# A change to a kernel

A Trainium2 kernel in raw Bass. Each change is traced through the code before it is run; then its result is given, and at the end why.

## The inputs

From the reference program:

~~~python
kernel_name = 'mk_audio_tower_d2_tok_audfeat512_r4_1dc763'
~~~

The reference program's inputs, by name, type and shape:

~~~text
x: float32 [64, 256, 64]
L0_tok_weight: float32 [128, 192]
L0_tok_bias: float32 [1, 128]
L0_attn_W_v: float32 [128, 128]
L0_attn_W_theta: float32 [128, 128]
L0_ffn_Wq: float32 [1024, 128]
L0_ffn_bq: float32 [1024]
L0_ffn_keys: float32 [8, 2, 128, 64]
L0_ffn_w_down_embed: float32 [16384, 128]
L0_ffn_w_up_embed: float32 [16384, 128]
L1_attn_Wq: float32 [128, 512]
L1_attn_Wk: float32 [128, 512]
L1_attn_Wv: float32 [128, 512]
L1_attn_Wo: float32 [512, 128]
L1_attn_bo: float32 [128]
L1_ffn_attn_w: float32 [128, 1]
L1_ffn_attn_b: float32 [1]
L1_ffn_gate_w: float32 [128, 8]
L1_ffn_gate_b: float32 [8]
L1_ffn_w1: float32 [8, 128, 512]
L1_ffn_b1: float32 [8, 512]
L1_ffn_w2: float32 [8, 512, 128]
L1_ffn_b2: float32 [8, 128]
~~~

## The kernel

This version passes the check below. Parts that the changes do not touch are left out, as marked.

~~~python
from contextlib import ExitStack
import concourse.bass as bass
from concourse import mybir
F32 = mybir.dt.float32
BF16 = mybir.dt.bfloat16
I32 = mybir.dt.int32
U32 = mybir.dt.uint32
ALU = mybir.AluOpType
ACT = mybir.ActivationFunctionType
AX = mybir.AxisListType
B, FRAMES, FEAT = 64, 256, 64
CTX = 3
N = 85
D = 128
KIN = CTX * FEAT // 2
HEADS, EXP, TOPK = 8, 128, 8
ROW = 2 * D
LH, LD = 8, 64
E, HID = 8, 512
HB = HID // D
LN_EPS = 1e-5
CLIP = 1e-3
DEN_EPS = 1e-9
NB = 3
GROUPS = B // NB
REST = B - GROUPS * NB
GT = NB * N
UNITS = 4
UR = HEADS * TOPK // UNITS
QSUM = 384
MAGIC = 0x5F3759DF
NEWTON = 3
EO = 4
USES = 3 * E
def tower(nc, xg, xl, tok_w, tok_b, wv_t, wth_t, pq_w, pq_b, pkeys, table, aq, ak, av, ao, abo,
          pool_w, pool_b, gate_w, gate_b, w1, b1, w2, b2, out, out_last):
    ctx = ExitStack()
    with ctx:
        def sb(name, shape, dt=F32):
            return ctx.enter_context(nc.sbuf_tensor(name, shape, dt))
        def bank(name):
            return ctx.enter_context(nc.psum_tensor(name, [128, 512], F32))
        def sem(name):
            return ctx.enter_context(nc.semaphore(name))
# ... lines 45 to 146 left out
        S = [bank("bank_s0"), bank("bank_s1")]
        U = bank("bank_u")
        Q = bank("bank_q")
        G = [bank("bank_l0"), bank("bank_l1")]
        X = [bank("bank_x0"), bank("bank_x1")]
# ... lines 152 to 217 left out
        l_h3 = sem("l_h3")
# ... lines 219 to 238 left out
        stored = sem("stored")
        carried = sem("carried")
        EARLY = 5 * 16
        LATE = 14 * 16
        NCONST = 11
        def expert_uses():
            uses = []
            for e in range(E):
                uses += [("hidden", e, 0)] + ([("out", e - 1, 0)] if e else []) + [("hidden", e, 1)]
            return uses + [("out", E - 1, 0)]
        uses = expert_uses()
        assert len(uses) == USES
        place = {use: i for i, use in enumerate(uses)}
        def uses_between(lo, hi):
            return list(enumerate(uses))[place["hidden", lo, 0]:place["hidden", hi, 0] if hi < E else USES]
        def first(v):
            return isinstance(v, int) and v <= 0
        def batches(g):
            return 0 if first(g) else g * NB - (NB - REST)
        def moves(g):
            return 0 if first(g) else g * 64 - 48
        class Chain:
            def __init__(self, eng, s, turn, per, short=None):
                short = per if short is None else short
                self.eng, self.s, self.n = eng, s, 0
                self.per = short if first(turn) else per
                self.base = 0 if first(turn) else turn * per - (per - short)
            def did(self, ins):
                ins.then_inc(self.s, 1)
                self.n += 1
            def wait(self, back=0):
                self.eng.wait_ge(self.s, self.base + (self.n - back))
            def end(self):
                assert self.n == self.per, (self.s, self.n, self.per)
        def run_steps(eng, step):
            def nb(g):
                return REST if g == 0 else NB if 0 < g <= GROUPS else 0
            for s in range(3):
                step(s, nb(s + 1), nb(s), nb(s - 1), nb(s - 2))
            for s in range(3, GROUPS):
                step(s, NB, NB, NB, NB)
            for s in range(GROUPS, GROUPS + 3):
                step(s, nb(s + 1), nb(s), nb(s - 1), nb(s - 2))
        block = ctx.enter_context(nc.Block())
        @block.sync
        def _(sp):
            def load_x(g, nb):
                if nb == NB:
                    sp.dma_start(x_s[:].rearrange("p c n -> p (c n)"), xg[bass.ds((g - 1) * KIN, KIN), :]).then_inc(x_in, 16)
                else:
                    sp.dma_start(x_s[:, :, 0:nb * N], xl.rearrange("p (c n) -> p c n", c=2)).then_inc(x_in, 16)
            def pack(g, nb):
                sp.wait_ge(a_h1, g + 1)
                sp.sem_inc(carried)
                if not first(g):
                    sp.wait_ge(t_kept, g * 2 - 1)
                    sp.sem_inc(carried)
                pieces = [(0, 0, N, 1, 0)]
                if nb == NB:
                    a = 128 - N
                    pieces = [(0, 0, N, 0, 0), (1, 0, a, 0, N), (1, a, N - a, 1, 0), (2, 0, N, 1, N - a)]
                for b, r, n, j, p in pieces:
                    sp.dma_start(h1p[p:p + n, j, :], h1[r:r + n, b, :]).then_inc(packed, 16)
            def unpack(g, j, nb):
                sp.wait_ge(t_h2, 2 * g + j)
                a = 128 - N
                if nb == REST:
                    pieces = [(0, 0, N, 0)]
                elif j == 0:
                    pieces = [(0, 0, N, 0), (1, 0, a, N)]
                else:
                    pieces = [(1, a, N - a, 0), (2, 0, N, N - a)]
                for b, r, n, p in pieces:
                    sp.dma_start(h2[r:r + n, b, :], h2p[p:p + n, j, :]).then_inc(unpacked, 16)
            def store(g, nb):
                sp.wait_ge(m_acc, g * E + E)
                sp.sem_inc(carried)
                if nb == NB:
                    sp.dma_start(out[bass.ds((g - 1) * D, D), :], acc[:].rearrange("p b n -> p (b n)")).then_inc(stored, 16)
                else:
                    sp.dma_start(out_last, acc[:, 0, :]).then_inc(stored, 16)
            load_x(0, REST)
            for dst, src in ((tok_ws[:], tok_w), (tok_bs[:], tok_b)):
                sp.dma_start(dst, src).then_inc(tokens_loaded, 16)
            for dst, src in ((ring[:, 0, 0:4, :], pq_w), (ring[:, 0, 4:8, :], pkeys)):
                sp.dma_start(dst.rearrange("p a b -> p (a b)"), src).then_inc(loaded, 16)
            sp.dma_start(ring[:, 1, 0, 0:HEADS], pq_b).then_inc(loaded, 16)
            for dst, src in ((wv_s[:], wv_t), (wth_s[:], wth_t)):
                sp.dma_start(dst, src).then_inc(loaded, 16)
            pack(0, REST)
            sp.wait_ge(setup_cb, 2)
            sp.dma_start(cb3[1:2, :], cbp[:, 0, :]).then_inc(split_moved, 16)
            sp.dma_start(cb3[2:3, :], cbp[:, 1, :]).then_inc(split_moved, 16)
            for dst, src in ((aq_s[:], aq), (ak_s[:], ak), (av_s[:], av), (ao_s[:].rearrange("p a b -> p (a b)"), ao),
                             (abo_s[:], abo), (pool_ws[:], pool_w), (pool_bs[:], pool_b), (gate_ws[:], gate_w),
                             (gate_bs[:], gate_b), (w1_s[:].rearrange("p e h -> p (e h)"), w1),
                             (w2_s[:].rearrange("p e m d -> p (e m d)"), w2),
                             (b1_s[:].rearrange("p e m -> p (e m)"), b1), (b2_s[:], b2)):
                sp.dma_start(dst, src).then_inc(late_loaded, 16)
            def step(s, nxt, cur, att, moe):
                if nxt:
                    sp.wait_ge(a_tok, s + 1)
                    sp.sem_inc(carried)
                    load_x(s + 1, nxt)
                if att:
                    unpack(s - 1, 1, att)
                if nxt:
                    pack(s + 1, nxt)
                if moe:
                    store(s - 2, moe)
                if cur == NB:
                    sp.wait_ge(l_h3, s)
                    sp.sem_inc(carried)
                    unpack(s, 0, cur)
            run_steps(sp, step)
            sp.wait_ge(stored, (GROUPS + 1) * 16)
        @block.gpsimd
        def _(pool):
            pool.memset(ident[:], 0.0).then_inc(pool_order, 1)
            pool.memset(ones[:], 1.0).then_inc(consts, 1)
            pool.memset(mean_col[:], 1.0 / N).then_inc(consts, 1)
            pool.memset(causal[:], 1.0).then_inc(pool_order, 1)
            pool.memset(own_batch[:], 1.0).then_inc(pool_order, 1)
            pool.memset(ones3[:], 0.0).then_inc(pool_order, 1)
            pool.wait_ge(pool_order, 4)
            pool.affine_select(out=ident[:], in_=ident[:], compare_op=ALU.not_equal, fill=1.0, base=0,
                               pattern=[[-1, 128]], channel_multiplier=1).then_inc(consts, 1)
            pool.affine_select(out=causal[:], in_=causal[:], compare_op=ALU.is_ge, fill=0.0, base=0,
                               pattern=[[1, N]], channel_multiplier=-1).then_inc(consts, 1)
            pool.affine_select(out=own_batch[:], in_=own_batch[:], compare_op=ALU.is_equal, fill=0.0, base=0,
                               pattern=[[1, NB], [0, E]], channel_multiplier=-1).then_inc(consts, 1)
            pool.affine_select(out=ones3[:], in_=ones3[:], compare_op=ALU.is_ge, fill=1.0, base=-3,
                               pattern=[[0, 128]], channel_multiplier=1).then_inc(consts, 1)
            pool.iota(iota8[:], pattern=[[1, 8]], base=0, channel_multiplier=0,
                      allow_small_or_imprecise_dtypes=True).then_inc(consts, 1)
            pool.memset(vx[:, :, :, LD:LD + 1], 1.0).then_inc(consts, 1)
            pool.memset(h1p[:], 0.0).then_inc(consts, 1)
            pool.memset(halves[:], 0.0).then_inc(pool_order, 1)
            pool.wait_ge(pool_order, 5)
            pool.memset(halves[0:LD, 0:1], 1.0).then_inc(consts, 1)
            pool.memset(halves[LD:D, 1:2], 1.0).then_inc(consts, 1)
            def gather(t, j, rows, first):
                pool.wait_ge(t_idx, t + 1)
                for u in range(UNITS):
                    if not first:
                        pool.wait_ge(u_sum, (t - 1) * UNITS + (u + 1))
                    pool.sem_inc(carried)
                    for k in range(UR):
                        c = u * UR + k
                        pool.indirect_dma_start(
                            ring[0:rows, u, k, :], None, table,
                            bass.IndirectOffsetOnAxis(ap=idx[0:rows, j, c:c + 1], axis=0)).then_inc(gathered[u], 16)
            gather(0, 1, N, True)
            for g in range(1, GROUPS + 1):
                gather(g * 2 - 1, 0, 128, False)
                gather(g * 2, 1, 128, False)
        @block.tensor
        def _(pe):
# ... lines 397 to 426 left out
            def a_out(g, nb):
# ... lines 428 to 432 left out
                ins.then_inc(a_out_ps, 1)
            def t_turn(t, rows):
                pe.wait_ge(t_q, t + 1)
                pe.transpose(qtp[:, 0:rows], q_s[0:rows, :], ident[0:rows, 0:rows]).then_inc(t_qt_ps, 1)
            def t_scores(t, rows):
                pe.wait_ge(t_qt, t + 1)
                for c in range(4):
                    if c >= 2:
                        pe.wait_ge(t_sc, t * 4 + (c - 1))
                    cols = slice(c * 512, c * 512 + 512)
                    mm(S[c % 2][0:rows, :], qt_s[:, 0:rows], ck[:, cols], start=True, stop=False)
                    mm(S[c % 2][0:rows, :], ones3[:, 0:rows], cb3[:, cols], start=False, stop=True).then_inc(t_sc_ps, 1)
            def unit_sum(t, u, rows):
                pe.wait_ge(u_up, t * UNITS + (u + 1))
                if u == 0 and not first(t):
                    pe.wait_ge(t_red, t)
                for c in range(UR // 4):
                    ins = mm(U[0:rows, :], ident[0:rows, 0:rows], ring[0:rows, u, 4 * c:4 * c + 4, D:ROW],
                             start=(u == 0 and c == 0), stop=(u == UNITS - 1 and c == UR // 4 - 1))
                ins.then_inc(u_sum, 1)
            def l_turn(g, nb):
                pe.wait_ge(l_z2, g + 1)
                if not first(g):
                    pe.wait_ge(r_gb, g)
                for b in range(nb):
                    ins = pe.transpose(G[0][:, b * N:b * N + N], z2[:, b, :], ident[0:N, 0:N])
                ins.then_inc(l_z2t_ps, 1)
            def l_queries(g, nb, bs):
                for b in bs:
                    if b == 0:
                        pe.wait_ge(l_z2t, g + 1)
                    if b == 2:
                        pe.wait_ge(l_qs, batches(g) + 1)
                    if b < nb:
                        mm(G[(b + 1) % 2][0:N, :], z2t[:, b * N:b * N + N], aq_s[:], start=True, stop=True).then_inc(l_q_ps, 1)
            def l_keys(g, nb, half):
                n = nb * N
                if nb == NB or half == 1:
                    pe.wait_ge(l_qs, batches(g) + (2 + half if nb == NB else 1))
                for m in range(2):
                    w = ak_s[:, (2 * half + m) * D:(2 * half + m + 1) * D]
                    ins = mm(G[half][:, m * n:m * n + n], w, z2t[:, 0:n], start=True, stop=True)
                ins.then_inc(l_k_ps, 1)
            def l_values(g, nb):
                for b in range(nb):
                    if b < 2:
                        pe.wait_ge(l_k, g * 2 + (b + 1))
                    else:
                        pe.wait_ge(l_v, batches(g) + 1)
                    mm(G[b % 2][0:N, :], z2t[:, b * N:b * N + N], av_s[:], start=True, stop=True).then_inc(l_v_ps, 1)
            def l_queries_turn(g, nb):
                for b in range(nb):
                    if b == 0:
# ... lines 486 to 494 left out
                    ins.then_inc(l_qt_ps, 1)
            def l_scores(g, nb, b):
                for odd in range(2):
                    if b:
                        pe.wait_ge(l_a, 2 * batches(g) + (2 * b - 1 + odd))
                    elif nb == NB:
                        pe.wait_ge(l_qt, batches(g) + (2 + odd))
                    else:
                        pe.wait_ge(l_v, batches(g) + 1)
                        pe.wait_ge(l_qt, batches(g) + 1)
                    if b:
                        pe.wait_ge(l_qt, batches(g) + (b + 1))
                    elif not odd:
                        pe.wait_ge(l_qt, batches(g) + nb)
                        for bb in range(nb):
                            for m in range(HB):
                                mm(G[0][0:N, QSUM + bb * LH + 2 * m:QSUM + bb * LH + 2 * m + 2], qt[:, bb, m, :], halves[:],
                                   start=True, stop=True)
                    r = slice(odd * LD, odd * LD + LD)
                    for m in range(HB):
                        ins = mm(G[odd][0:N, m * N:m * N + N], kt[r, m, b * N:b * N + N], qt[r, b, m, :],
                                 start=True, stop=True)
                    ins.then_inc(l_s_ps, 1)
            def l_weighted(g, b):
                for odd in range(2):
                    pe.wait_ge(l_s, 2 * batches(g) + (2 * b + 1 + odd))
                    for m in range(HB):
                        ins = mm(G[odd][0:N, m * (LD + 1):(m + 1) * (LD + 1)], sm[:, odd, m, :], vx[:, b, 2 * m + odd, :],
                                 start=True, stop=True)
                    ins.then_inc(l_a_ps, 1)
            def l_out(g, nb):
                for b in range(nb):
                    if b < 2:
                        pe.wait_ge(l_a, 2 * batches(g) + (2 * nb - 1 + (b if nb == NB else 1)))
                    else:
                        pe.wait_ge(l_at, batches(g) + 1)
                    for m in range(HB):
                        ins = pe.transpose(G[b % 2][:, m * N:m * N + N],
                                           at_s[:, b, 2 * m:2 * m + 2, :].rearrange("p a d -> p (a d)"), ident[0:N, 0:N])
                    ins.then_inc(l_at_ps, 1)
                for b in range(nb):
                    pe.wait_ge(l_at, batches(g) + (max(b, 1) + 1 if nb == NB else 1))
                    o = G[1][0:N, b * D:b * D + D]
                    for m in range(HB):
                        mm(o, att[:, b, m, :], ao_s[:, m, :], start=(m == 0), stop=False)
                    ins = mm(o, ones[0:1, 0:N], abo_s[:], start=False, stop=True)
                ins.then_inc(l_o_ps, 1)
            def l_turn_out(g, nb):
                pe.wait_ge(l_z3, g + 1)
                for b in range(nb):
                    pe.transpose(G[0][:, b * N:b * N + N], z3[:, b, :], ident[0:N, 0:N])
                for b in range(nb):
                    ins = pe.transpose(G[1][:, b * N:b * N + N], h3[:, b, :], ident[0:N, 0:N])
                ins.then_inc(l_z3t_ps, 1)
            def route(g, nb):
                n = nb * N
                pe.wait_ge(l_z3t, g + 1)
                mm(G[0][0:1, 0:n], pool_ws[:], z3t[:, 0:nb, :].rearrange("p b n -> p (b n)"), start=True, stop=True).then_inc(r_sc_ps, 1)
                pe.wait_ge(l_h3t, g + 1)
                pe.wait_ge(r_aw, g + 1)
                mm(G[1][:, 0:n], ones[0:1, :], pw[:, 0:nb, :].rearrange("p b n -> p (b n)"), start=True, stop=True).then_inc(r_aw_ps, 1)
                pe.wait_ge(r_pool, g + 1)
                mm(G[0][0:nb, 256:256 + E], pooled[:, 0:nb], gate_ws[:], start=True, stop=False)
                mm(G[0][0:nb, 256:256 + E], ones[0:1, 0:nb], gate_bs[:], start=False, stop=True).then_inc(r_gate_ps, 1)
            def spread_gates(g, nb):
                pe.wait_ge(r_gd, g + 1)
                mm(G[0][:, 320:320 + nb * E], ones[0:nb, :], gd[0:nb, 0:nb, :].rearrange("p b e -> p (b e)"), start=True, stop=True).then_inc(r_gb_ps, 1)
            def experts(g, nb, lo, hi):
                n = nb * N
                x = z3t[:, 0:nb, :].rearrange("p b n -> p (b n)")
                for i, (what, e, half) in uses_between(lo, hi):
                    if not (first(g) and i < 2):
                        pe.wait_ge(x_out, g * USES + (i - 1))
                    if what == "hidden":
                        if i == 0:
                            pe.wait_ge(l_z3t, g + 1)
                        for m in range(2):
                            k = 2 * half + m
                            ins = mm(X[i % 2][:, m * n:m * n + n], w1_s[:, e, k * D:(k + 1) * D], x, start=True, stop=True)
                    else:
                        pe.wait_ge(x_out, g * USES + (place["hidden", e, 1] + 1))
                        for m in range(HB):
                            ins = mm(X[i % 2][:, 0:n], w2_s[:, e, m, :], ht[:, e % 2, m, 0:n], start=(m == 0), stop=(m == HB - 1))
                    ins.then_inc(x_ps, 1)
# ... lines 579 to 607 left out
            pe.wait_ge(setup_dve, 4)
            def step(s, nxt, cur, att, moe):
                t0 = s * 2 - 1
                rows = 128 if cur == NB else N
# ... lines 612 to 640 left out
                if cur == NB:
                    unit_sum(t0, 2, 128)
                if nxt:
                    a_values(s + 1, nxt)
                    a_kv_of(s + 1, nxt)
                    a_out(s + 1, nxt)
                if att:
                    l_keys(s - 1, att, 1)
                    l_values(s - 1, att)
                    l_queries_turn(s - 1, att)
                if att:
                    l_scores(s - 1, att, 0)
                if nxt:
                    t_turn(t0 + 2, 128)
                if att:
                    l_weighted(s - 1, 0)
                if nxt:
                    t_scores(t0 + 2, 128)
                if att == NB:
                    l_scores(s - 1, att, 1)
                if cur == NB:
                    unit_sum(t0, 3, 128)
                if att == NB:
                    l_weighted(s - 1, 1)
                    l_scores(s - 1, att, 2)
                if moe:
                    experts(s - 2, moe, 5, 6)
                if att == NB:
                    l_weighted(s - 1, 2)
                if cur:
                    unit_sum(t0 + 1, 0, rows)
                if moe:
                    experts(s - 2, moe, 6, 7)
                if att:
                    l_out(s - 1, att)
                if moe:
                    experts(s - 2, moe, 7, E)
                if cur:
                    unit_sum(t0 + 1, 1, rows)
                if att:
                    l_turn_out(s - 1, att)
                if cur:
                    unit_sum(t0 + 1, 2, rows)
                if att:
                    route(s - 1, att)
                    experts(s - 1, att, 0, 1)
                if cur:
                    unit_sum(t0 + 1, 3, rows)
            run_steps(pe, step)
        @block.scalar
        def _(act):
            def copy(o, i, scale=1.0):
                return act.activation(o, i, ACT.Copy, scale=scale)
            def a_rows(g, nb):
                act.wait_ge(a_tok, g + 1)
                copy(h0[:, 0:nb, :].rearrange("p b d -> p (b d)"), S[0][0:N, 0:nb * D]).then_inc(a_h0, 1)
            def a_gram_of(g, nb):
                act.wait_ge(a_gram_ps, g + 1)
                copy(gram[:, 0:nb, :].rearrange("p b d -> p (b d)"), S[0][:, 0:nb * D])
                copy(zmean[:, 0:nb], S[1][:, NB * N:NB * N + nb])
                copy(z0t[:, 0:nb, :].rearrange("p b n -> p (b n)"), S[1][:, 0:nb * N]).then_inc(a_gram, 1)
            def a_kv_of(g, nb):
                act.wait_ge(a_gv_ps, g + 1)
                copy(rmean[:, 0:nb, :].rearrange("p b d -> p (b d)"), S[1][0:1, 0:nb * D])
                copy(gv[:, 0:nb, :].rearrange("p b d -> p (b d)"), S[0][:, 0:nb * D]).then_inc(a_gv, 1)
                act.wait_ge(a_kv_ps, g + 1)
                copy(kv[:, 0:nb, :].rearrange("p b d -> p (b d)"), S[0][:, 0:nb * D],
                     scale=1.0 / (N * float(D) ** 0.5)).then_inc(a_kv, 1)
            def t_turn(t, j, rows):
                act.wait_ge(t_q, t + 1)
                act.wait_ge(t_qt_ps, t + 1)
                copy(qt_s[:, 0:rows], qtp[:, 0:rows]).then_inc(t_qt, 1)
                copy(qrep[0:rows, j, :], q_s[0:rows, :]).then_inc(t_qrep, 1)
            def t_keep(t, j, rows):
                if not isinstance(t, int) or t >= 2:
                    act.wait_ge(t_h2, t - 1)
                copy(hres[0:rows, j, :], h1p[0:rows, j, :]).then_inc(t_kept, 1)
            def t_scores(t, rows):
                if not first(t):
                    act.wait_ge(t_idx, t)
                for c in range(4):
                    act.wait_ge(t_sc_ps, t * 4 + (c + 1))
                    copy(sc[0:rows, 4 * c:4 * c + 4, :].rearrange("p a b -> p (a b)"), S[c % 2][0:rows, :]).then_inc(t_sc, 1)
            def t_soft(t, rows):
                act.wait_ge(t_es, t + 1)
                act.activation(es[0:rows, :, :], es[0:rows, :, :], ACT.Exp).then_inc(t_ee, 1)
            def unit_gelu(t, u, rows):
                act.wait_ge(u_arg, t * UNITS + (u + 1))
                act.activation(th[0:rows, :], xu[0:rows, :], ACT.Gelu_apprx_tanh).then_inc(u_th, 1)
            def unit_scale(t, u, rows):
                act.wait_ge(u_v, t * UNITS + (u + 1))
                for k in range(UR):
                    up = ring[0:rows, u, k, D:ROW]
                    ins = act.activation(up, up, ACT.Copy, scale=vu[0:rows, u, k:k + 1])
                ins.then_inc(u_up, 1)
            def l_turn(g, nb):
                n = nb * N
                act.wait_ge(l_z2t_ps, g + 1)
                copy(z2t[:, 0:n], G[0][:, 0:n]).then_inc(l_z2t, 1)
            def l_keys(g, nb, half):
                n = nb * N
                act.wait_ge(l_k_ps, g * 2 + (half + 1))
                act.activation(kt[:, 2 * half:2 * half + 2, 0:n],
                               G[half][:, 0:2 * n].rearrange("p (m n) -> p m n", m=2), ACT.Exp).then_inc(l_k, 1)
            def l_queries(g, nb):
                for b in range(nb):
                    act.wait_ge(l_qs, batches(g) + (b + 1))
                    act.activation(qe[:, b, :, :], qe[:, b, :, :], ACT.Exp).then_inc(l_qe, 1)
            def l_values(g, nb):
                for b in range(nb):
                    act.wait_ge(l_v_ps, batches(g) + (b + 1))
                    copy(vx[:, b, :, 0:LD], G[b % 2][0:N, :].rearrange("p (h d) -> p h d", h=LH)).then_inc(l_v, 1)
                for b in range(nb):
                    act.wait_ge(l_qt_ps, batches(g) + (b + 1))
                    copy(qt[:, b, :, :].rearrange("p m n -> p (m n)"), G[(b + 1) % 2][:, 0:HB * N]).then_inc(l_qt, 1)
            def l_out(g, nb):
                for b in range(nb):
                    act.wait_ge(l_at_ps, batches(g) + (b + 1))
                    copy(att[:, b, :, :].rearrange("p m n -> p (m n)"), G[b % 2][:, 0:HB * N]).then_inc(l_at, 1)
            def l_turn_out(g, nb):
                act.wait_ge(l_z3t_ps, g + 1)
                copy(z3t[:, 0:nb, :].rearrange("p b n -> p (b n)"), G[0][:, 0:nb * N]).then_inc(l_z3t, 1)
            def l_residual(g, nb):
                if not first(g):
                    act.wait_ge(m_acc, g * E - (E - 1))
                copy(h3t[:, 0:nb, :].rearrange("p b n -> p (b n)"), G[1][:, 0:nb * N]).then_inc(l_h3t, 1)
            def pool_soft(g, nb):
                act.wait_ge(r_sub, g + 1)
                act.activation(pw[:, 0:nb, :], pw[:, 0:nb, :], ACT.Exp).then_inc(r_exp, 1)
            def gate_soft(g, nb):
                act.wait_ge(r_gsub, g + 1)
                act.activation(gl[0:nb, 1, :], gl[0:nb, 0, :], ACT.Exp).then_inc(r_gexp, 1)
            def spread_gates(g, nb):
                act.wait_ge(r_gb_ps, g + 1)
                copy(gb[:, 0:nb, :].rearrange("p b e -> p (b e)"), G[0][:, 320:320 + nb * E]).then_inc(r_gb, 1)
            def experts(g, nb, lo, hi):
                n = nb * N
                for i, (what, e, half) in uses_between(lo, hi):
                    act.wait_ge(x_ps, g * USES + (i + 1))
                    if what == "hidden":
                        for m in range(2):
                            k = 2 * half + m
                            ins = act.activation(ht[:, e % 2, k, 0:n], X[i % 2][:, m * n:m * n + n], ACT.Gelu,
                                                 bias=b1_s[:, e, k:k + 1])
                    else:
                        if not (first(g) and e < EO):
                            act.wait_ge(m_acc, g * E + (e - EO + 1))
                        ins = act.activation(eo[:, e % EO, 0:nb, :].rearrange("p b n -> p (b n)"), X[i % 2][:, 0:n],
                                             ACT.Gelu, bias=b2_s[:, e:e + 1])
                    ins.then_inc(x_out, 1)
# ... lines 791 to 801 left out
            t_soft(0, N)
            def step(s, nxt, cur, att, moe):
                t0 = s * 2 - 1
                rows = 128 if cur == NB else N
# ... lines 806 to 837 left out
                if att:
                    l_keys(s - 1, att, 0)
                if nxt:
                    a_kv_of(s + 1, nxt)
                if att:
                    l_queries(s - 1, att)
                    l_keys(s - 1, att, 1)
                if cur:
                    unit_gelu(t0 + 1, 0, rows)
                if att:
                    l_values(s - 1, att)
                if cur == NB:
                    unit_scale(t0, 3, 128)
                if nxt:
                    t_turn(t0 + 2, 0, 128)
                    t_scores(t0 + 2, 128)
                if cur:
                    unit_gelu(t0 + 1, 1, rows)
                    unit_scale(t0 + 1, 0, rows)
                if moe:
                    experts(s - 2, moe, 5, 6)
                    experts(s - 2, moe, 6, 7)
                if att:
                    l_out(s - 1, att)
                if nxt:
                    t_keep(t0 + 2, 0, 128)
                if cur:
                    unit_scale(t0 + 1, 1, rows)
                if cur:
                    unit_gelu(t0 + 1, 2, rows)
                if moe:
                    experts(s - 2, moe, 7, E)
                if nxt:
                    t_soft(t0 + 2, 128)
                if cur:
                    unit_scale(t0 + 1, 2, rows)
                if att:
                    l_turn_out(s - 1, att)
                    l_residual(s - 1, att)
                if cur:
                    unit_gelu(t0 + 1, 3, rows)
                if att:
                    pool_soft(s - 1, att)
                if cur:
                    unit_scale(t0 + 1, 3, rows)
                if att:
                    gate_soft(s - 1, att)
                    experts(s - 1, att, 0, 1)
            run_steps(act, step)
        A_SHORT, L_SHORT = 14, 39
        A_STEPS, T_STEPS, L_STEPS, R_STEPS = 18, 76, 55, 13
        @block.vector
        def _(dve):
            tt, ts, stt = dve.tensor_tensor, dve.tensor_scalar, dve.scalar_tensor_tensor
            def rsqrt(sets):
                sets = [(ch, mv, w[:, 0, 0:nb], w[:, 1, 0:nb], w[:, 2, 0:nb], w[:, 3, 0:nb].bitcast(U32))
                        for ch, mv, w, nb in sets]
                for ch, mv, v, y, a, bits in sets:
                    ch.wait()
                    ch.did(ts(v, mv, LN_EPS, None, ALU.add))
                for ch, mv, v, y, a, bits in sets:
                    ch.wait()
                    ch.did(ts(bits, v.bitcast(U32), 1, None, ALU.logical_shift_right))
                for ch, mv, v, y, a, bits in sets:
                    ch.wait()
                    ch.did(ts(y.bitcast(I32), bits.bitcast(I32), -1.0, float(MAGIC), ALU.mult, ALU.add))
                for _ in range(NEWTON):
                    for ch, mv, v, y, a, bits in sets:
                        ch.wait()
                        ch.did(tt(a, y, y, ALU.mult))
                    for ch, mv, v, y, a, bits in sets:
                        ch.wait()
                        ch.did(stt(a, a, -0.5, v, ALU.mult, ALU.mult))
                    for ch, mv, v, y, a, bits in sets:
                        ch.wait()
                        ch.did(stt(y, a, 1.5, y, ALU.add, ALU.mult))
            def normalise(sets):
                for ch, src, dst, st, mv, w, nb, done in sets:
                    for b in range(nb):
                        ch.did(dve.bn_stats(st[:, b, :], src[:, b, :]))
                for ch, src, dst, st, mv, w, nb, done in sets:
                    ch.wait()
                dve.sem_inc(carried)
                for ch, src, dst, st, mv, w, nb, done in sets:
                    for b in range(nb):
                        ch.did(dve.bn_aggr(mv[:, b, :], st[:, b, :]))
                rsqrt([(ch, mv[:, 0:nb, 1], w, nb) for ch, src, dst, st, mv, w, nb, done in sets])
                for ch, src, dst, st, mv, w, nb, done in sets:
                    ch.wait()
                    for b in range(nb):
# ... lines 928 to 944 left out
            def a_rows(g, nb):
                dve.wait_ge(a_h0, g + 1)
                return Chain(dve, a_dve, g, A_STEPS, A_SHORT), h0, z0, st0, mv0, nw0, nb, a_z0
            def l_rows(g, nb):
                dve.wait_ge(unpacked, moves(g) + (64 if nb == NB else 16))
                return Chain(dve, l_dve, g, L_STEPS, L_SHORT), h2, z2, st2, mv2, nw2, nb, l_z2
            def a_add(g, nb):
# ... lines 952 to 954 left out
                tt(h1[:, 0:nb, :].rearrange("p b d -> p (b d)"), S[1][0:N, 0:nb * D],
                   h0[:, 0:nb, :].rearrange("p b d -> p (b d)"), ALU.add).then_inc(a_h1, 1)
            def t_normalise(t, g, j, rows, nb=NB):
                r = slice(0, rows)
                ch = Chain(dve, t_dve, t, T_STEPS)
# ... lines 960 to 970 left out
                return ch
            def t_best(t, rows, ch, lo, hi):
                r = slice(0, rows)
                for c in range(lo, hi):
                    dve.wait_ge(t_sc, t * 4 + (c + 1))
                    dve.sem_inc(carried)
                    for i in range(4 * c, 4 * c + 4):
                        ch.did(dve.max(s8[r, i, :], sc[r, i, :]))
                    if c > lo:
                        ch.wait(4)
                        dve.sem_inc(carried)
                        for i in range(4 * c - 4, 4 * c):
                            dve.max_index(i8[r, i, :], s8[r, i, :], sc[r, i, :]).then_inc(t_dve, 1)
                            ch.n += 1
                ch.wait()
                dve.sem_inc(carried)
                for i in range(4 * hi - 4, 4 * hi):
                    ch.did(dve.max_index(i8[r, i, :], s8[r, i, :], sc[r, i, :]))
            def t_pairs(t, rows, ch):
                r = slice(0, rows)
                ch.wait()
# ... lines 992 to 1005 left out
                return ch
            def t_decode(t, j, rows, ch):
                r = slice(0, rows)
                ch.wait()
# ... lines 1010 to 1020 left out
                stt(idx[r, j, :], iab[r, 0, :], float(EXP), iab[r, 1, :], ALU.mult, ALU.add).then_inc(t_idx, 1)
            def t_share(t, j, rows, ch):
                r = slice(0, rows)
                dve.wait_ge(t_ee, t + 1)
                ch.did(dve.tensor_reduce(den[r, 0, :], es[r], AX.X, ALU.add))
                ch.wait()
                ch.did(dve.reciprocal(den[r, 1, :], den[r, 0, :]))
                ch.wait()
                ch.did(tt(smh[r, j, :].rearrange("p (h k) -> p h k", h=HEADS), es[r],
                          den[r, 1, :].unsqueeze(2).to_broadcast([rows, HEADS, TOPK]), ALU.mult))
                ch.wait()
                ch.end()
            def unit_dots(t, j, u, rows, latest=None):
                r = slice(0, rows)
                dve.wait_ge(gathered[u], t * (UR * 16) + UR * 16)
                if latest is not None:
                    dve.wait_ge(t_qrep, latest + 1)
                dve.sem_inc(carried)
                for k in range(UR):
                    w = ring[r, u, k, 0:D]
                    ins = dve.tensor_tensor_reduce(w, w, qrep[r, j, :], 1.0, 0.0, ALU.mult, ALU.add, xu[r, k:k + 1])
                ins.then_inc(u_arg, 1)
            def unit_share(t, j, u, rows):
                r = slice(0, rows)
                dve.wait_ge(u_th, t * UNITS + (u + 1))
                tt(vu[r, u, :], th[r], smh[r, j, u * UR:u * UR + UR], ALU.mult).then_inc(u_v, 1)
            def end_tile(t, g, j, rows):
                r = slice(0, rows)
                dve.wait_ge(u_sum, t * UNITS + UNITS)
                dve.tensor_reduce(usum[r], U[r].rearrange("p (k d) -> p d k", k=4), AX.X, ALU.add).then_inc(t_red, 1)
                if j == 1 and not first(g):
                    dve.wait_ge(unpacked, moves(g))
                if j == 0 and not first(g - 1):
                    dve.wait_ge(unpacked, moves(g - 1) + 32)
                dve.wait_ge(t_kept, t + 1)
                dve.wait_ge(t_red, t + 1)
                tt(h2p[r, j, :], usum[r], hres[r, j, :], ALU.add).then_inc(t_h2, 1)
            def l_queries(g, nb, ch, bs):
                for b in bs:
                    if b >= nb:
                        continue
                    dve.wait_ge(l_q_ps, batches(g) + (b + 1))
                    q = G[(b + 1) % 2][0:N, :].rearrange("p (h d) -> p h d", h=LH)
                    ch.did(dve.tensor_reduce(mx[:, b, :], q, AX.X, ALU.max))
                    ch.wait()
                    tt(qe[:, b, :, :], q, mx[:, b, :].unsqueeze(2).to_broadcast([N, LH, LD]), ALU.subtract).then_inc(l_qs, 1)
            def l_bounds(g, nb, ch):
                dve.wait_ge(l_s_ps, 2 * batches(g) + 1)
                ch.did(ts(dn[:, 0:nb, 0, :], G[0][0:N, QSUM:QSUM + nb * LH].rearrange("p (b h) -> p b h", b=nb),
                          CLIP * float(LD) ** 0.5, None, ALU.mult))
            def l_mask(g, b):
                for odd in range(2):
                    dve.wait_ge(l_s_ps, 2 * batches(g) + (2 * b + 1 + odd))
                    tt(sm[:, odd, :, :], G[odd][0:N, 0:HB * N].rearrange("p (m n) -> p m n", m=HB),
                       causal[:].unsqueeze(1).to_broadcast([N, HB, N]), ALU.mult).then_inc(l_s, 1)
            def l_divide(g, b, ch):
                a = [G[odd][0:N, 0:HB * (LD + 1)].rearrange("p (m d) -> p m d", m=HB) for odd in range(2)]
                def heads(x, odd):
                    return x.rearrange("p (m o) -> p o m", o=2)[:, odd, :]
                ch.wait()
                for odd in range(2):
                    dve.wait_ge(l_a_ps, 2 * batches(g) + (2 * b + 1 + odd))
                    ch.did(tt(heads(dn[:, b, 1, :], odd), a[odd][:, :, LD], heads(dn[:, b, 0, :], odd), ALU.max))
                ch.wait()
                ch.did(dve.reciprocal(dn[:, b, 2, :], dn[:, b, 1, :]))
                ch.wait()
                for odd in range(2):
                    tt(at_s[:, b, :, :].rearrange("p (m o) d -> p o m d", o=2)[:, odd, :, :], a[odd][:, :, 0:LD],
                       heads(dn[:, b, 2, :], odd).unsqueeze(2).to_broadcast([N, HB, LD]), ALU.mult).then_inc(l_a, 1)
            def l_add(g, nb, ch):
                dve.wait_ge(l_o_ps, g + 1)
                tt(h3[:, 0:nb, :].rearrange("p b d -> p (b d)"), G[1][0:N, 0:nb * D],
                   h2[:, 0:nb, :].rearrange("p b d -> p (b d)"), ALU.add).then_inc(l_h3, 1)
                dve.wait_ge(l_h3, g + 1)
                normalise([(ch, h3, z3, st2, mv2, nw2, nb, l_z3)])
            def pool_scores(g, nb, ch):
                dve.wait_ge(r_sc_ps, g + 1)
                s = pw[:, 0:nb, :]
                ch.did(ts(s, G[0][0:1, 0:nb * N].rearrange("p (b n) -> p b n", b=nb), pool_bs[:], None, ALU.add))
                ch.wait()
                ch.did(dve.tensor_reduce(pmx[:, 0, 0:nb], s, AX.X, ALU.max))
                ch.wait()
                tt(s, s, pmx[:, 0, 0:nb].unsqueeze(2).to_broadcast([1, nb, N]), ALU.subtract).then_inc(r_sub, 1)
            def pool_rows(g, nb, ch):
                s = pw[:, 0:nb, :]
                dve.wait_ge(r_exp, g + 1)
                ch.did(dve.tensor_reduce(pmx[:, 0, 0:nb], s, AX.X, ALU.add))
                ch.wait()
                ch.did(dve.reciprocal(pmx[:, 1, 0:nb], pmx[:, 0, 0:nb]))
                ch.wait()
                tt(s, s, pmx[:, 1, 0:nb].unsqueeze(2).to_broadcast([1, nb, N]), ALU.mult).then_inc(r_aw, 1)
                dve.wait_ge(r_aw_ps, g + 1)
                ch.did(tt(pz[:, 0:nb, :], z3t[:, 0:nb, :], G[1][:, 0:nb * N].rearrange("p (b n) -> p b n", b=nb), ALU.mult))
                ch.wait()
                dve.tensor_reduce(pooled[:, 0:nb], pz[:, 0:nb, :], AX.X, ALU.add).then_inc(r_pool, 1)
                p = slice(0, nb)
                dve.wait_ge(r_gate_ps, g + 1)
                lg = G[0][p, 256:256 + E]
                ch.did(dve.tensor_reduce(g1[p, 0:1], lg, AX.X, ALU.max))
                ch.wait()
                ts(gl[p, 0, :], lg, g1[p, 0:1], None, ALU.subtract).then_inc(r_gsub, 1)
                ch.end()
            def gates(g, nb):
                ch = Chain(dve, r_dve, g, R_STEPS)
                p = slice(0, nb)
# ... lines 1126 to 1156 left out
                ch.end()
            def experts(g, nb, lo, hi):
                if lo == 0:
                    dve.wait_ge(r_gb, g + 1)
                    dve.wait_ge(l_h3t, g + 1)
                for i, (what, e, _) in uses_between(lo, hi):
                    if what == "hidden":
                        continue
                    dve.wait_ge(x_out, g * USES + (i + 1))
                    if e > 0:
                        dve.wait_ge(m_acc, g * E + e)
                    elif not first(g):
                        dve.wait_ge(stored, g * 16)
                    before = acc if e else h3t
                    for b in range(nb):
                        ins = stt(acc[:, b, :], eo[:, e % EO, b, :], gb[:, b, e:e + 1], before[:, b, :], ALU.mult, ALU.add)
                    ins.then_inc(m_acc, 1)
# ... lines 1174 to 1195 left out
            t_share(0, 1, N, ch)
            def step(s, nxt, cur, att, moe):
                t0 = s * 2 - 1
                rows = 128 if cur == NB else N
# ... lines 1200 to 1245 left out
                if cur:
                    unit_share(t0 + 1, 1, 0, rows)
                if nxt:
                    tc = t_normalise(t0 + 2, s + 1, 0, 128, nxt)
                if att:
                    l_bounds(s - 1, att, lc)
                    l_mask(s - 1, 0)
                    l_divide(s - 1, 0, lc)
                if cur:
                    unit_dots(t0 + 1, 1, 1, rows, t0 + 2 if nxt else None)
                if att == NB:
                    l_mask(s - 1, 1)
                if nxt:
                    t_best(t0 + 2, 128, tc, 0, 2)
                if att == NB:
                    l_divide(s - 1, 1, lc)
                if cur:
                    unit_share(t0 + 1, 1, 1, rows)
                if cur == NB:
                    end_tile(t0, s, 0, 128)
                if att == NB:
                    l_mask(s - 1, 2)
                if nxt:
                    t_best(t0 + 2, 128, tc, 2, 4)
                if att == NB:
                    l_divide(s - 1, 2, lc)
                if nxt:
                    t_pairs(t0 + 2, 128, tc)
                    t_decode(t0 + 2, 0, 128, tc)
                if cur:
                    unit_dots(t0 + 1, 1, 2, rows)
                if moe:
                    experts(s - 2, moe, 5, 7)
                if cur:
                    unit_share(t0 + 1, 1, 2, rows)
                if att:
                    l_add(s - 1, att, lc)
                if nxt:
                    t_share(t0 + 2, 0, 128, tc)
                if cur:
                    unit_dots(t0 + 1, 1, 3, rows)
                if att:
                    pool_scores(s - 1, att, lc)
                if moe:
                    experts(s - 2, moe, 7, E)
                if cur:
                    unit_share(t0 + 1, 1, 3, rows)
                if att:
                    pool_rows(s - 1, att, lc)
            run_steps(dve, step)
def kernel(**inputs):
    import numpy as _np
    import concourse.bacc as _bacc
    from concourse import mybir as _mybir
    from concourse.bass_utils import run_bass_kernel_spmd as _run
    a = {k: _np.asarray(v) for k, v in inputs.items()}
    x = a["x"][:, :CTX * N, :].reshape(B, N, 2, KIN).transpose(0, 3, 2, 1)
    full = x[:GROUPS * NB].reshape(GROUPS, NB, KIN, 2, N).transpose(0, 2, 3, 1, 4)
    keys = a["L0_ffn_keys"].transpose(1, 3, 0, 2)
    data = {
        "xg": full.reshape(GROUPS * KIN, 2 * GT),
        "xl": x[GROUPS * NB:].transpose(1, 2, 0, 3).reshape(KIN, 2 * REST * N),
        "tok_w": a["L0_tok_weight"].T.reshape(2, KIN, D).transpose(1, 0, 2),
        "tok_b": a["L0_tok_bias"],
        "wv_t": a["L0_attn_W_v"].T,
        "wth_t": a["L0_attn_W_theta"].T,
        "pq_w": a["L0_ffn_Wq"].reshape(HEADS, 128, D).transpose(1, 0, 2).reshape(128, HEADS * D),
        "pq_b": a["L0_ffn_bq"].reshape(HEADS, 128).T,
        "pkeys": keys.reshape(128, HEADS * EXP),
        "table": _np.concatenate([a["L0_ffn_w_down_embed"], a["L0_ffn_w_up_embed"]], axis=1),
        "aq": a["L1_attn_Wq"],
        "ak": a["L1_attn_Wk"],
        "av": a["L1_attn_Wv"],
        "ao": a["L1_attn_Wo"].reshape(HB, D, D).transpose(1, 0, 2).reshape(D, HB * D),
        "abo": a["L1_attn_bo"].reshape(1, D),
        "pool_w": a["L1_ffn_attn_w"],
        "pool_b": a["L1_ffn_attn_b"].reshape(1, 1),
        "gate_w": a["L1_ffn_gate_w"],
        "gate_b": a["L1_ffn_gate_b"].reshape(1, E),
        "w1": a["L1_ffn_w1"].transpose(1, 0, 2).reshape(D, E * HID),
        "b1": a["L1_ffn_b1"].reshape(E, HB, D).transpose(2, 0, 1).reshape(D, E * HB),
        "w2": a["L1_ffn_w2"].reshape(E, HB, D, D).transpose(2, 0, 1, 3).reshape(D, E * HB * D),
        "b2": a["L1_ffn_b2"].T,
# ... lines 1329 to 1331 left out
    for name, v in data.items():
        v = _np.ascontiguousarray(v)
        arrays[f"in_{name}_dram"] = v
        args.append(nc.dram_tensor(f"in_{name}_dram", v.shape, _mybir.dt.from_np(v.dtype), kind="ExternalInput").ap())
    outs = []
    for i, shape in enumerate([(GROUPS * D, GT), (D, REST * N)]):
        outs.append(nc.dram_tensor(f"out_{i}_dram", shape, F32, kind="ExternalOutput").ap())
    tower(nc, *args, *outs)
    r = _run(nc, [arrays], core_ids=[0])
    main = _np.asarray(r.results[0]["out_0_dram"]).reshape(GROUPS, D, NB, N).transpose(0, 2, 3, 1).reshape(GROUPS * NB, N, D)
    last = _np.asarray(r.results[0]["out_1_dram"]).reshape(D, REST, N).transpose(1, 2, 0)
    return _np.ascontiguousarray(_np.concatenate([main, last], axis=0))
~~~

## The check

Each version is built for the chip and then run in the instruction-level simulator with its race detector on. The run must end, and the outputs must be finite and agree with the reference within bounds. A version can fail by a data race, a semaphore race, a deadlock, NaN or inf, wrong values, a read of memory that it has not written, or a refusal by the build. The simulator fills memory that was never written with NaN and refuses most reads of bytes that still belong to an earlier tile. The race detector takes semaphore waits and drains, with what follows from them, as order. Queue order serves between TensorE's matmuls and transposes, except in the row-tile case below; on another engine it does not order a compute instruction's write after an earlier compute instruction's read, whatever the distance. It also counts as data races, when nothing orders them, two engines on one PSUM bank and 32-partition quadrant, reads included; two matmuls from different row tiles of one tiling mode into one bank and quadrant; and two Pool instructions in which different Q7 cores both read or both write the same 16 partitions, the cores being counted from each operand's start partition. A wait on an engine's compute instruction covers its earlier compute instructions. Most reads of SBUF or PSUM bytes last written under another tensor's name are refused, padding included.

## Change 1, to the kernel above

~~~diff
--- before.py
+++ after.py
@@ -270,15 +270,16 @@
                 self.eng.wait_ge(self.s, self.base + (self.n - back))
             def end(self):
                 assert self.n == self.per, (self.s, self.n, self.per)
-        def run_steps(eng, step):
+        def run_steps(eng, step, last_step):
             def nb(g):
                 return REST if g == 0 else NB if 0 < g <= GROUPS else 0
             for s in range(3):
                 step(s, nb(s + 1), nb(s), nb(s - 1), nb(s - 2))
             for s in range(3, GROUPS):
                 step(s, NB, NB, NB, NB)
-            for s in range(GROUPS, GROUPS + 3):
-                step(s, nb(s + 1), nb(s), nb(s - 1), nb(s - 2))
+            last_step(GROUPS)
+            step(GROUPS + 1, 0, 0, NB, 0)
+            step(GROUPS + 2, 0, 0, 0, NB)
         block = ctx.enter_context(nc.Block())
         @block.sync
         def _(sp):
@@ -346,11 +347,19 @@
                     pack(s + 1, nxt)
                 if moe:
                     store(s - 2, moe)
+                if s == GROUPS + 1:
+                    store(s - 2, NB)
                 if cur == NB:
                     sp.wait_ge(l_h3, s)
                     sp.sem_inc(carried)
                     unpack(s, 0, cur)
-            run_steps(sp, step)
+            def last_step(s):
+                unpack(s - 1, 1, NB)
+                store(s - 2, NB)
+                sp.wait_ge(l_h3, s)
+                sp.sem_inc(carried)
+                unpack(s, 0, NB)
+            run_steps(sp, step, last_step)
             sp.wait_ge(stored, (GROUPS + 1) * 16)
         @block.gpsimd
         def _(pool):
@@ -686,7 +695,47 @@
                     experts(s - 1, att, 0, 1)
                 if cur:
                     unit_sum(t0 + 1, 3, rows)
-            run_steps(pe, step)
+            def last_step(s):
+                a, b = s * 2 - 1, s * 2
+                spread_gates(s - 2, NB)
+                t_turn(b, 128)
+                t_scores(b, 128)
+                experts(s - 2, NB, 1, 3)
+                unit_sum(a, 0, 128)
+                l_turn(s - 1, NB)
+                l_queries(s - 1, NB, (0, 1))
+                experts(s - 2, NB, 3, 4)
+                l_queries(s - 1, NB, (2,))
+                l_keys(s - 1, NB, 0)
+                l_keys(s - 1, NB, 1)
+                l_values(s - 1, NB)
+                l_queries_turn(s - 1, NB)
+                experts(s - 2, NB, 4, 5)
+                unit_sum(a, 1, 128)
+                l_scores(s - 1, NB, 0)
+                experts(s - 2, NB, 5, 6)
+                l_weighted(s - 1, 0)
+                l_scores(s - 1, NB, 1)
+                experts(s - 2, NB, 6, 7)
+                l_weighted(s - 1, 1)
+                l_scores(s - 1, NB, 2)
+                experts(s - 2, NB, 7, E)
+                unit_sum(a, 2, 128)
+                l_weighted(s - 1, 2)
+                l_out(s - 1, NB)
+                unit_sum(a, 3, 128)
+                l_turn_out(s - 1, NB)
+                route(s - 1, NB)
+                experts(s - 1, NB, 0, 1)
+                unit_sum(b, 0, 128)
+                spread_gates(s - 1, NB)
+                experts(s - 1, NB, 1, 3)
+                unit_sum(b, 1, 128)
+                experts(s - 1, NB, 3, 5)
+                unit_sum(b, 2, 128)
+                experts(s - 1, NB, 5, E)
+                unit_sum(b, 3, 128)
+            run_steps(pe, step, last_step)
         @block.scalar
         def _(act):
             def copy(o, i, scale=1.0):
@@ -883,7 +932,49 @@
                 if att:
                     gate_soft(s - 1, att)
                     experts(s - 1, att, 0, 1)
-            run_steps(act, step)
+            def last_step(s):
+                a, b = s * 2 - 1, s * 2
+                unit_gelu(a, 0, 128)
+                unit_scale(a, 0, 128)
+                spread_gates(s - 2, NB)
+                t_turn(b, 1, 128)
+                t_scores(b, 128)
+                t_keep(b, 1, 128)
+                experts(s - 2, NB, 1, 3)
+                unit_gelu(a, 1, 128)
+                unit_scale(a, 1, 128)
+                l_turn(s - 1, NB)
+                experts(s - 2, NB, 3, 4)
+                l_keys(s - 1, NB, 0)
+                l_queries(s - 1, NB)
+                l_keys(s - 1, NB, 1)
+                t_soft(b, 128)
+                l_values(s - 1, NB)
+                experts(s - 2, NB, 4, 5)
+                unit_gelu(a, 2, 128)
+                unit_scale(a, 2, 128)
+                experts(s - 2, NB, 5, E)
+                l_out(s - 1, NB)
+                unit_gelu(a, 3, 128)
+                unit_scale(a, 3, 128)
+                l_turn_out(s - 1, NB)
+                l_residual(s - 1, NB)
+                pool_soft(s - 1, NB)
+                gate_soft(s - 1, NB)
+                experts(s - 1, NB, 0, 1)
+                unit_gelu(b, 0, 128)
+                unit_scale(b, 0, 128)
+                spread_gates(s - 1, NB)
+                experts(s - 1, NB, 1, 3)
+                unit_gelu(b, 1, 128)
+                unit_scale(b, 1, 128)
+                experts(s - 1, NB, 3, 5)
+                unit_gelu(b, 2, 128)
+                unit_scale(b, 2, 128)
+                experts(s - 1, NB, 5, E)
+                unit_gelu(b, 3, 128)
+                unit_scale(b, 3, 128)
+            run_steps(act, step, last_step)
         A_SHORT, L_SHORT = 14, 39
         A_STEPS, T_STEPS, L_STEPS, R_STEPS = 18, 76, 55, 13
         @block.vector
@@ -1292,7 +1383,59 @@
                     unit_share(t0 + 1, 1, 3, rows)
                 if att:
                     pool_rows(s - 1, att, lc)
-            run_steps(dve, step)
+            def last_step(s):
+                a, b = s * 2 - 1, s * 2
+                unit_dots(a, 0, 0, 128)
+                gates(s - 2, NB)
+                unit_share(a, 0, 0, 128)
+                end_tile(a - 1, s - 1, 1, 128)
+                tc = t_normalise(b, s, 1, 128)
+                experts(s - 2, NB, 0, 2)
+                sets = [l_rows(s - 1, NB)]
+                normalise(sets)
+                lc = sets[0][0]
+                unit_dots(a, 0, 1, 128, b)
+                t_best(b, 128, tc, 0, 2)
+                unit_share(a, 0, 1, 128)
+                l_queries(s - 1, NB, lc, (0, 1))
+                experts(s - 2, NB, 2, 3)
+                t_best(b, 128, tc, 2, 4)
+                l_queries(s - 1, NB, lc, (2,))
+                t_pairs(b, 128, tc)
+                t_decode(b, 1, 128, tc)
+                unit_dots(a, 0, 2, 128)
+                t_share(b, 1, 128, tc)
+                l_bounds(s - 1, NB, lc)
+                l_mask(s - 1, 0)
+                experts(s - 2, NB, 3, 5)
+                l_divide(s - 1, 0, lc)
+                l_mask(s - 1, 1)
+                unit_share(a, 0, 2, 128)
+                l_divide(s - 1, 1, lc)
+                l_mask(s - 1, 2)
+                experts(s - 2, NB, 5, 7)
+                l_divide(s - 1, 2, lc)
+                unit_dots(a, 0, 3, 128)
+                experts(s - 2, NB, 7, E)
+                unit_share(a, 0, 3, 128)
+                l_add(s - 1, NB, lc)
+                pool_scores(s - 1, NB, lc)
+                pool_rows(s - 1, NB, lc)
+                unit_dots(b, 1, 0, 128)
+                gates(s - 1, NB)
+                unit_share(b, 1, 0, 128)
+                end_tile(a, s, 0, 128)
+                experts(s - 1, NB, 0, 2)
+                unit_dots(b, 1, 1, 128)
+                unit_share(b, 1, 1, 128)
+                experts(s - 1, NB, 2, 4)
+                unit_dots(b, 1, 2, 128)
+                unit_share(b, 1, 2, 128)
+                experts(s - 1, NB, 4, 6)
+                unit_dots(b, 1, 3, 128)
+                unit_share(b, 1, 3, 128)
+                experts(s - 1, NB, 6, E)
+            run_steps(dve, step, last_step)
 def kernel(**inputs):
     import numpy as _np
     import concourse.bacc as _bacc
~~~

### Trace

1. Diff, in order.
 - `run_steps` takes `last_step`: s=21 is replaced by `last_step(21)`, then `step(22,0,0,NB,0)` and `step(23,0,0,0,NB)`.
 - Sync: `store(s - 2, NB)` at s=22, plus a `last_step` with `unpack(20,1)`, `store(19)` and `unpack(21,0)`. It touches `t_h2`, `m_acc`, `l_h3`, `unpacked` and `stored`.
 - Tensor: a flat `last_step` over banks S, U, G and X. It finishes experts of group 19, runs L1 of group 20, and runs all experts of group 20.
 - Scalar: the same work in its own order (`u_up`, `u_th`, `x_out`, `l_*`).
 - Vector: the same work in its own order (`u_v`, `l_s`, `l_a`, `m_acc`, `l_dve`, `t_dve`).
 - Pool is unchanged. No new tensor, shape or semaphore appears.

2. Group coverage. B=64 and NB=3 give GROUPS=21, REST=1. Do all groups still get their experts? `last_step(21)` covers group 19 from use 2 on, and group 20 from use 0 to 23. Step 22 has moe=0 and att=3, so `route(21)` and `experts(21,0,1)` run there; step 23 ends group 21. Stores are 19 in `last_step`, 20 at s=22 and 21 at s=23, so `stored` reaches 22*16. Coverage closes. The opening lines of `step` on the compute engines are left out and are not guessed at.

3. Sync waits. `unpack(20,1)` waits `t_h2 >= 41`, given by `end_tile(40, 20, 1)` early on Vector. `store(19)` waits `m_acc >= 160`. `unpack(21,0)` waits `l_h3 >= 21` and `t_h2 >= 42`. The `store(20)` at s=22 waits `m_acc >= 168`, and `last_step` does contain all eight accumulations of group 20. Counts agree.

4. Tile 42 buffers. Is `q_s` overwritten too early? `unit_dots(..., t0 + 2)` of step 20 waited `t_qrep >= 42` before `t_normalise(42)`, so the Scalar read is past. `sc` is guarded by `t_idx >= 42`, `hres[:,1]` by `t_h2 >= 41`, and `smh[:,1]` by `u_sum` in `end_tile(40)`. `t_normalise` is partly left out. The printed guards hold.

5. Use numbers, needed for the X banks. The `uses` list runs H0a=0, H0b=1, H1a=2, O0=3, H1b=4, H2a=5, O1=6, H2b=7, H3a=8, O2=9, H3b=10, H4a=11, O3=12, H4b=13, H5a=14, O4=15, H5b=16, up to O7=23. So `experts(g,4,5)` is uses 11 to 13 and `experts(g,5,6)` is uses 14 to 16. The tensor side waits `x_out >= g * USES + (i - 1)`, which means that use i-2 has been copied out of the same bank.

6. First stretch of `last_step`, group 19 (base 19*24=456).
 - Scalar `unit_gelu(41,0)` and `unit_scale(41,0)` need Vector `unit_dots`, `gates(19)` and `unit_share(41,0,0)`, none waiting on later printed Scalar work; `gates` is partly left out.
 - `experts(19,1,3)` on Scalar needs Tensor uses 2 to 7, and `m_acc` up to 150, which group 18 supplies. Vector `experts(19,0,2)` needs `x_out >= 460`, reached there.
 - `unit_share(41,0,1)` comes before `l_queries`, so Scalar reaches `l_turn` and Tensor gets `l_z2t`.
 - `t_pairs(42)` follows `l_queries(20, ..., (2,))`, so Scalar `t_soft(42)` is satisfied after `l_keys(20,1)`.
 This stretch advances on the printed lines.

7. Middle stretch, on all three engines.
 Scalar order: `l_values(20)`, `experts(19,4,5)`, `unit_gelu(41,2)`, `unit_scale(41,2)`, `experts(19,5,E)`.
 Vector order: `unit_dots(a, 0, 2, 128)`, `t_share(42)`, `l_bounds`, `l_mask(20,0)`, `experts(19,3,5)`, `l_divide(20,0)`, `l_mask(20,1)`, `unit_share(a, 0, 2, 128)`.
 Tensor order: `experts(19,4,5)`, `unit_sum(41,1)`, `l_scores(20,0)`, `experts(19,5,6)`, `l_weighted(20,0)`.
 Could these block one another?

8. Follow Tensor. After Scalar's `experts(19,4,5)`, uses 0 to 13 are copied, so `x_out` is 456+14=470. Use 14 waits 469 and issues. Use 15 (O4) waits 470 for both of its conditions and issues. Use 16 waits 456+15=471, the copy of use 14.

9. Who brings `x_out` to 471? Only Scalar's `experts(19,5,E)`, which stands behind `unit_scale(41,2)`. Scalar passes `unit_gelu(41,2)`, as `unit_dots(41,0,2)` was issued before `t_share`. Then `act.wait_ge(u_v, t * UNITS + (u + 1))` asks for 41*4+3=167. Tiles 0 to 40 and units 0 and 1 of tile 41 give 166. The missing increment is Vector's `unit_share(a, 0, 2, 128)`.

10. Can Vector get there? `l_mask(20,0)` passes, since Tensor finished `l_scores(20,0)` first. `experts(19,3,5)` needs O3, `x_out >= 456+13`, which is satisfied. `l_divide(20,0)` then waits `l_a_ps >= 2 * batches(20) + 1`. `batches(20)` is 60-2=58, so the wait is for 117, while groups 0 to 19 gave 116. Only `l_weighted(20,0)` raises it, and that call stands on Tensor behind use 16.

11. The loop is closed: Tensor use 16 waits for Scalar's copy of use 14; Scalar waits in `unit_scale(41,2)` for Vector; Vector waits in `l_divide(20,0)` for `l_weighted(20,0)`; Tensor issues that only after use 16. Does a queue allow a bypass? The Trainium skill's "PSUM — Partial Sum Buffer" page gives strict FIFO for Scalar and Vector, and matmuls in program order for Tensor, with only weight loads pulled ahead. None of the blocked instructions can be skipped.

12. Does the ordinary `step` hold the same loop? There Tensor's `l_weighted(s - 1, 0)` precedes `experts(s - 2, moe, 5, 6)`, so the edge from `l_divide` to use 16 is absent. The new order puts that call behind the expert uses.

13. Remaining places, briefly. `eo` reuse for O4 asks `m_acc >= 153`, which `experts(19,0,2)` supplies. Chain totals stay the same, as the same helpers run once per group, so the `end()` assertions hold on the printed counts. No new operand raises a hardware rule.

14. Weighing: the printed accesses before the stall are ordered by their semaphores, and no build refusal shows. The three-engine cycle in `last_step(21)` depends on no timing and is met on every schedule. The run is forecast to stop with Tensor at `x_out >= 471`, Scalar at `u_v >= 167` and Vector at `l_a_ps >= 117`.

Verdict before the run: it deadlocks (chance of passing: 2 in 100).

### Result

The version deadlocked.

~~~text
DeadlockException: Deadlock detected!
simulate(): machine quiescent with 60 timeline(s) still parked — deadlock:
  core 0 I-16689: parked on SemWait { wait: SyncWait { sync_type: semaphore, id: 186, ant_name: Some("x_out"), wait_mode: sem_ge_imm, wait_value: Some(471), wait_reg: None }, receive_overhead_ns: 29 }
  core 0 I-23569: parked on SemWait { wait: SyncWait { sync_type: semaphore, id: 141, ant_name: Some("u_v"), wait_mode: sem_ge_imm, wait_value: Some(167), wait_reg: None }, receive_overhead_ns: 8 }
[cut]
~~~

## Trying a fix

Step 11 found this loop: x_out 471 is Tensor's use 16, u_v 167 Scalar's unit_scale(41, 2); Vector's l_a_ps wait is cut. unit_share must precede l_divide(20, 0); advancing only Tensor's l_weighted would leave Vector in l_mask(20, 1), whose scores follow use 16.

~~~diff
--- before.py
+++ after.py
@@ -1409,7 +1409,7 @@
                 l_mask(s - 1, 0)
                 experts(s - 2, NB, 3, 5)
+                unit_share(a, 0, 2, 128)
                 l_divide(s - 1, 0, lc)
                 l_mask(s - 1, 1)
-                unit_share(a, 0, 2, 128)
                 l_divide(s - 1, 1, lc)
                 l_mask(s - 1, 2)
~~~

unit_share(41, 2) then needs only a GELU whose input is already issued, so u_v reaches 167, Scalar copies use 14 and Tensor reaches l_weighted(20, 0). Later output copies need m_acc up to 156, supplied before l_divide. Semaphore totals stay unchanged, xu and th stay guarded, and the remaining printed order advances. The risk is a second stall or race in left-out lines, or in step 22 with moe=0; it appears small. Chance of passing: 84 in 100.

The patched version passed the check.

The run confirms that `last_step` and steps 22 and 23 now finish with accepted values and no race reported; the patched version was not run on a chip. The patch cures the cycle and keeps the rest of the change, with no new wait. "Later output copies need m_acc up to 156" holds only for group 19; group 20's last needs 164. "`unit_share` must precede `l_divide(20, 0)`" is too strong: by the printed lines, moving both `l_weighted(20, 0)` and `l_scores(20, 1)` ahead of `experts(19, 5, 6)` on Tensor would also break this cycle (not run).

## Why change 1 failed

The rule comes from the code and the message: a cycle of `wait_ge` over in-order queues never ends. In the passing kernel's `step`, Tensor's `l_weighted(s - 1, 0)` precedes `experts(s - 2, moe, 5, 6)`, so the divide never depended on use 16. The full group's `l_scores(s - 1, att, 1)` precedes it too, so neither did the next mask. On the other side, the last `unit_scale` that Scalar calls before its `experts(s - 2, moe, 5, 6)` is the one for unit 0 of tile `t0 + 1`, and Vector's `unit_share` for that unit stands before `l_divide(s - 1, 0, lc)`. A chip would hang too (not run): the PSUM page gives strict FIFO for Scalar and Vector, and matmuls in program order.

The trace in hindsight. The forecast was right, by the real cause. Steps 8 to 11 decided it, and their arithmetic recounts. Step 12 names one of the orders that kept this cycle out of the ordinary `step`. Steps 2, 4 and 6 touch left-out lines (the opening of `step`, `t_normalise`, `gates`) and say so; the cycle does not rest on them. The patched version shows that the remaining order of `last_step` completes in the simulator, with its values and chain counts accepted. No second fault showed.

To carry over. When a shared step is rewritten as separate flat orders per engine, follow each new order until every engine stands at a wait, and check whether the increment each needs lies behind another engine's blocked call; here the loop ran through three engines.
